# A change to a kernel

A Trainium2 kernel in Tile for eight cores. Each change is traced through the code before it is run; then its result is given, and at the end why.

## The inputs

From the reference program:

~~~python
kernel_name = 'mk_hybrid_d1_jaxref_r4_0cd301'
~~~

The reference program's inputs, by name, type and shape, before any split over the cores:

~~~text
L0_attn_a_x: bfloat16 [8, 512, 256]
L0_attn_a_w_qkv: bfloat16 [768, 256]
L0_attn_a_w_proj: bfloat16 [256, 256]
L0_attn_b_in_proj_weight: bfloat16 [768, 256]
L0_attn_b_in_proj_bias: bfloat16 [768]
L0_attn_b_rel_pos_keys: bfloat16 [33, 256]
L0_attn_b_out_w: bfloat16 [256, 256]
L0_attn_b_out_b: bfloat16 [256]
L0_ffn_Wq: bfloat16 [256, 256]
L0_ffn_bq: bfloat16 [256]
L0_ffn_Wk: bfloat16 [256, 256]
L0_ffn_bk: bfloat16 [256]
L0_ffn_Wv: bfloat16 [256, 256]
L0_ffn_bv: bfloat16 [256]
L0_ffn_Wo: bfloat16 [256, 256]
L0_ffn_bo: bfloat16 [256]
L0_ffn_router_w: bfloat16 [256, 1]
L0_ffn_router_b: bfloat16 [1]
L0_ffn_W1: bfloat16 [4, 256, 1024]
L0_ffn_b1: bfloat16 [4, 1024]
L0_ffn_W2: bfloat16 [4, 1024, 256]
L0_ffn_b2: bfloat16 [4, 256]
L0_ffn_ln1_g: bfloat16 [256]
L0_ffn_ln1_b: bfloat16 [256]
L0_ffn_ln2_g: bfloat16 [256]
L0_ffn_ln2_b: bfloat16 [256]
~~~

## The kernel

This version passes the check below. Lines that stand in the diff are not repeated here, as marked.

~~~python
import concourse.bass as bass
import concourse.tile as tile
from concourse import mybir
F32 = mybir.dt.float32
F16 = mybir.dt.float16
BF = mybir.dt.bfloat16
I32 = mybir.dt.int32
ACTF = mybir.ActivationFunctionType
# ... lines 9 to 15 stand in the diff
    return ap.rearrange("p (h d) -> p h d", d=16)
def flat(ap):
    return ap.rearrange("p a b -> p (a b)")
class Net:
    def __init__(self, tc, ins, outs):
        self.tc, self.nc = tc, tc.nc
        self.ins = {k[3:]: v[tuple(slice(None) for _ in v.shape)] for k, v in ins.items()}
        self.out = outs[0][:, :, :]
    def mm_tile(self, shape, dtype=F32):
        return self.psum.tile(shape, dtype, name="mm", tag="mm", bufs=2)
    def load(self):
        nc, c, ins = self.nc, self.const, self.ins
# ... lines 28 to 34 stand in the diff
        nc.sync.dma_start(out=self.xb[1][:], in_=xin[1])
        nc.scalar.dma_start(out=self.wa_nat[:, 4:6], in_=wsrc[:, 4:6])
        nc.sync.dma_start(out=self.xb[2][:], in_=xin[2])
        nc.sync.dma_start(out=self.xb[3][:], in_=xin[3])
        self.wpa_nat = c.tile([128, 2, 256], BF, name="wpa_nat")
        nc.sync.dma_start(out=self.wpa_nat[:], in_=ins["attn_a_w_proj"].rearrange("(i p) c -> p i c", p=128))
        self.wf_nat = {}
        for n in "qkv":
            t = c.tile([128, 2, 256], BF, name="wf" + n)
            nc.sync.dma_start(out=t[:], in_=ins["ffn_W" + n].rearrange("(i p) o -> p i o", p=128))
            self.wf_nat[n] = t
        ib = ins["attn_b_in_proj_bias"].unsqueeze(0)
        self.brow = c.tile([1, 4, 256], BF, name="brow")
        for k, src in enumerate((ins["ffn_bq"].unsqueeze(0), ins["ffn_bk"].unsqueeze(0), ib[:, 0:256], ib[:, 256:512])):
            nc.sync.dma_start(out=self.brow[:, k, :], in_=src)
        def bc(name, src, n=256):
            t = c.tile([128, n], BF, name=name)
            nc.sync.dma_start(out=t[:], in_=src.partition_broadcast(128))
            return t
        self.bvf = bc("bvf", ins["ffn_bv"])
        self.wof = c.tile([128, 4, 256], BF, name="wof")
        nc.gpsimd.memset(self.wof[:], 0.0)
        src = ins["ffn_Wo"].rearrange("(i j d) o -> j d i o", i=4, j=4, d=16)
        for j in range(4):
            nc.sync.dma_start(out=self.wof[32 * j:32 * j + 16, :, :], in_=src[j])
        nc.sync.dma_start(out=self.wof[16:17, 0, :], in_=ins["ffn_bo"].unsqueeze(0))
        self.g1 = bc("g1", ins["ffn_ln1_g"])
        self.b1n = bc("b1n", ins["ffn_ln1_b"])
        self.rw = bc("rw", ins["ffn_router_w"].rearrange("a b -> (a b)"))
        self.rb = bc("rb", ins["ffn_router_b"], 1)
        self.b1nat = c.tile([32, 128], BF, name="b1nat")
        nc.sync.dma_start(out=self.b1nat[:], in_=ins["ffn_b1"].rearrange("e (f p) -> (e f) p", p=128))
        self.b2row = c.tile([1, 4, 256], BF, name="b2row")
        nc.sync.dma_start(out=self.b2row[:], in_=ins["ffn_b2"].unsqueeze(0))
        self.w1 = c.tile([128, 4, 2, 1024], BF, name="w1")
        self.w2 = c.tile([128, 4, 8, 256], BF, name="w2")
        for e in range(4):
            nc.sync.dma_start(out=self.w1[:, e], in_=ins["ffn_W1"][e].rearrange("(a p) f -> p a f", p=128))
# ... lines 73 to 79 stand in the diff
        self.bvb = bc("bvb", ins["attn_b_in_proj_bias"][512:768])
        self.rel_nat = c.tile([33, 4, 32], BF, name="rel_nat")
        nc.gpsimd.memset(self.rel_nat[:], 0.0)
        for h in range(4):
            nc.sync.dma_start(out=self.rel_nat[:, h, 0:16], in_=ins["attn_b_rel_pos_keys"][:, 0:16])
        self.ob_row_src = ins["attn_b_out_b"].unsqueeze(0)
    def consts(self):
        nc, c = self.nc, self.const
        self.id_bf = c.tile([128, 128], BF, name="id_bf")
        self.id_h = c.tile([128, 128], F16, name="id_h")
        for t in (self.id_bf, self.id_h):
            nc.vector.memset(t[:], 0.0)
            nc.gpsimd.affine_select(out=t[:], in_=t[:], pattern=[[-1, 128]], compare_op=ALU.not_equal, fill=1.0, base=0, channel_multiplier=1)
        self.tri = c.tile([128, 128], BF, name="tri")
        nc.vector.memset(self.tri[:], 1.0)
# ... lines 95 to 101 stand in the diff
        self.eps = c.tile([128, 1], F32, name="eps")
        nc.vector.memset(self.eps[:], 1e-5)
        self.mhalf = c.tile([128, 1], F32, name="mhalf")
        nc.vector.memset(self.mhalf[:], -0.5)
        self.c512 = c.tile([128, 1], F32, name="c512")
        nc.vector.memset(self.c512[:], 512e-14)
    def transposed(self, nat, i0):
        ps = self.mm_tile([128, 2, 256], BF)
        for a in range(2):
            for i in range(2):
                self.nc.tensor.transpose(ps[:, a, i * 128:(i + 1) * 128], nat[:, i0 + i, a * 128:(a + 1) * 128], self.id_bf[:])
        return ps
    def padded_qk(self, nat, i0, name, copy):
        nc = self.nc
        w = self.const.tile([128, 2, 16, 32], BF, name=name)
        nc.vector.memset(w[:], 0.0)
        ps = self.transposed(nat, i0)
        for a in range(2):
            copy(w[:, a, :, 0:16], heads(ps[:, a]))
        return w
    def plain_v(self, nat, name):
        w = self.const.tile([128, 2, 256], BF, name=name)
        ps = self.transposed(nat, 4)
        self.nc.vector.tensor_copy(w[:], ps[:])
# ... lines 126 to 132 stand in the diff
        wo = c.tile([128, 4, 256], BF, name=name)
        ps = self.mm_tile([128, 4, 256], BF)
        for i in range(4):
            for a in range(2):
                nc.tensor.transpose(ps[:, i, a * 128:(a + 1) * 128], flat(npad[:, a, 4 * i:4 * i + 4, :]), self.id_bf[:])
        nc.vector.tensor_copy(wo[:], ps[:])
        if bias is not None:
            nc.sync.dma_start(out=wo[16:17, 0, :], in_=bias)
        return wo
    def prep_a(self):
        nc = self.nc
        self.wq_a = self.padded_qk(self.wa_nat, 0, "wq_a", nc.vector.tensor_copy)
        self.wk_a = self.padded_qk(self.wa_nat, 2, "wk_a", nc.scalar.copy)
        self.wv_a = self.plain_v(self.wa_nat, "wv_a")
    def prep_ffn(self):
        nc, c = self.nc, self.const
        self.wo_a = self.padded_out_proj(self.wpa_nat, "wo_a", None)
        self.wq_f = c.tile([128, 2, 16, 32], BF, name="wq_f")
        self.wk_f = c.tile([128, 2, 16, 32], BF, name="wk_f")
        for t, n in ((self.wq_f, "q"), (self.wk_f, "k")):
            nc.gpsimd.memset(t[:], 0.0)
# ... lines 154 to 160 stand in the diff
        for w in range(4):
            for i in range(4):
                nc.tensor.matmul(ps[:, w * 4 + i:w * 4 + i + 1], lhsT=flat(bpad[:, w, 4 * i:4 * i + 4, :]), rhs=self.ones_row[:, 0:1], start=True, stop=True)
        self.bcol = c.tile([128, 4, 4], F32, name="bcol")
        nc.vector.tensor_copy(self.bcol[:], ps[:].rearrange("p (w i) -> p w i", i=4))
    def prep_moe(self):
        nc, c = self.nc, self.const
        ps = self.mm_tile([128, 32], BF)
        nc.tensor.transpose(ps[:], self.b1nat[:], self.id_bf[0:32, 0:32])
        b1c = c.tile([128, 4, 8], BF, name="b1c")
        nc.vector.tensor_copy(b1c[:], ps[:].rearrange("p (e f) -> p e f", f=8))
        self.nb1 = c.tile([128, 4, 8], F32, name="nb1")
        nc.vector.tensor_scalar(self.nb1[:], b1c[:], -1.0, None, ALU.mult)
        self.crow = c.tile([1, 4, 256], F16, name="crow")
        for e in range(4):
            ps = self.mm_tile([1, 256])
            for f in range(8):
                nc.tensor.matmul(ps[:], lhsT=b1c[:, e, f:f + 1], rhs=self.w2[:, e, f, :], start=f == 0, stop=f == 7)
            nc.vector.tensor_tensor(self.crow[:, e, :], ps[:], self.b2row[:, e, :], ALU.add)
    def prep_b(self):
        nc, c = self.nc, self.const
        self.wq_b = self.padded_qk(self.wb_nat, 0, "wq_b", nc.vector.tensor_copy)
        self.wk_b = self.padded_qk(self.wb_nat, 2, "wk_b", nc.vector.tensor_copy)
        self.wv_b = self.plain_v(self.wb_nat, "wv_b")
# ... lines 185 to 218 stand in the diff
        mv, r = self.stats(src)
        self.nc.vector.tensor_scalar(dst, src, mv[:, 0:1], r[:], ALU.subtract, ALU.mult)
# ... lines 221 to 229 stand in the diff
        ps = self.mm_tile([128, 2, 128], F16)
        for a in range(2):
# ... lines 232 to 242 stand in the diff
                    nc.tensor.matmul(ps[:, i, :], lhsT=flat(w[:, a, 4 * i:4 * i + 4, :]), rhs=xT[:, a, :], start=a == 0, stop=a == 1)
            if b is None:
                if n == "k":
                    nc.scalar.copy(dst[:], ps[:])
# ... lines 247 to 256 stand in the diff
        if bv is None:
            nc.vector.tensor_copy(va[:, :, 0:16], heads(ps[:]))
# ... lines 259 to 269 stand in the diff
            nc.scalar.activation(l[:], l[:], ACTF.Exp, scale=-1.0)
            nc.vector.tensor_tensor(OT[:], o[:], l[:], ALU.mult)
        else:
            nc.scalar.activation(l[:], ssh[:], ACTF.Ln, scale=1.0 + 512e-8, bias=self.c512[:])
            nc.scalar.activation(l[:], l[:], ACTF.Exp, scale=-1.0)
            nc.vector.scalar_tensor_tensor(ssh[:], ssh[:], 1e-6, vs8[:].unsqueeze(2).to_broadcast([128, 4, 128]), ALU.add, ALU.mult)
# ... lines 276 to 303 stand in the diff
        ps = self.mm_tile([128, 256])
# ... lines 305 to 363 stand in the diff
        nc.vector.tensor_copy(ki[:], key[:])
        nc.vector.tensor_copy(kf[:], ki[:])
        nc.vector.tensor_tensor(up[:], kf[:], key[:], ALU.is_gt)
        nc.vector.tensor_tensor(ki[:], kf[:], up[:], ALU.subtract)
        nc.vector.tensor_single_scalar(ki[:], ki[:], 3, ALU.bitwise_and)
        msk = sm.tile([128, 4], F32, name="msk")
        for e in range(4):
# ... lines 371 to 500 stand in the diff
        tc.sbuf_pool(name="const", bufs=1) as const,
# ... lines 502 to 509 stand in the diff
        net.run()
~~~

## The check

Each version is built for the chip and then run in the instruction-level simulator with its race detector on. The run must end, and the outputs must be finite and agree with the reference within bounds. A version can fail by a data race, a semaphore race, a deadlock, NaN or inf, wrong values, a read of memory that it has not written, or a refusal by the build. The simulator fills memory that was never written with NaN and refuses most reads of bytes that still belong to an earlier tile. Tile gives a tile its slot at its first write; tiles of one tag take their slots in the order in which the code first writes them, while other ready work may be reordered; a deadlock over slots is found when the kernel is built.

## Change 1, to the kernel above

~~~diff
--- before.py
+++ after.py
@@ -9,7 +9,7 @@
 ALU = mybir.AluOpType
 GROUPS = [list(range(8))]
 NT = 4
-BIG = float(2 ** 20)
+SEL = 128.0
 def input_shard_spec():
     return {"L0_attn_a_x": (("core_a", "core_b", "hbm"), None, None)}
 def heads(ap):
@@ -28,7 +28,7 @@
         xin = ins["attn_a_x"][0].rearrange("(i p) f -> i p f", p=128)
         self.x = [c.tile([128, 256], F32, name=f"x{t}") for t in range(NT)]
         self.xb = [c.tile([128, 256], BF, name=f"xb{t}") for t in range(NT)]
-        self.wa_nat = c.tile([128, 6, 256], BF, name="wa_nat")
+        self.wa_nat = c.tile([128, 6, 256], BF, name="wa_nat", tag="w_nat")
         wsrc = ins["attn_a_w_qkv"].rearrange("(i p) c -> p i c", p=128)
         nc.sync.dma_start(out=self.xb[0][:], in_=xin[0])
         nc.scalar.dma_start(out=self.wa_nat[:, 0:4], in_=wsrc[:, 0:4])
@@ -73,7 +73,7 @@
             nc.sync.dma_start(out=self.w2[:, e], in_=ins["ffn_W2"][e].rearrange("(a p) f -> p a f", p=128))
         self.g2 = bc("g2", ins["ffn_ln2_g"])
         self.b2n = bc("b2n", ins["ffn_ln2_b"])
-        self.wb_nat = c.tile([128, 6, 256], BF, name="wb_nat")
+        self.wb_nat = c.tile([128, 6, 256], BF, name="wb_nat", tag="w_nat")
         nc.sync.dma_start(out=self.wb_nat[:], in_=ins["attn_b_in_proj_weight"].rearrange("(i p) c -> p i c", p=128))
         self.wpb_nat = c.tile([128, 2, 256], BF, name="wpb_nat")
         nc.sync.dma_start(out=self.wpb_nat[:], in_=ins["attn_b_out_w"].rearrange("(i p) c -> p i c", p=128))
@@ -95,7 +95,7 @@
         nc.gpsimd.affine_select(out=self.tri[:], in_=self.tri[:], pattern=[[1, 128]], compare_op=ALU.is_ge, fill=0.0, base=0, channel_multiplier=-1)
         self.ones_row = c.tile([1, 128], BF, name="ones_row")
         nc.vector.memset(self.ones_row[:], 1.0)
-        self.zrow = c.tile([1, 512], BF, name="zrow")
+        self.zrow = c.tile([128, 128], BF, name="zrow")
         nc.vector.memset(self.zrow[:], 0.0)
         self.ones_col = c.tile([128, 1], F16, name="ones_col")
         nc.vector.memset(self.ones_col[:], 1.0)
@@ -126,7 +126,7 @@
         return w
     def padded_out_proj(self, nat, name, bias):
         nc, c = self.nc, self.const
-        npad = c.tile([128, 2, 16, 32], BF, name=name + "_np")
+        npad = c.tile([128, 2, 16, 32], BF, name="npad", tag="npad")
         nc.gpsimd.memset(npad[:], 0.0)
         for a in range(2):
             nc.vector.tensor_copy(npad[:, a, :, 0:16], heads(nat[:, a]))
@@ -154,7 +154,7 @@
             for a in range(2):
                 nc.vector.tensor_copy(t[:, a, :, 0:16], heads(self.wf_nat[n][:, a]))
         self.wv_f = self.wf_nat["v"]
-        bpad = c.tile([1, 4, 16, 32], BF, name="bpad")
+        bpad = self.act.tile([1, 4, 16, 32], BF, name="bpad", tag="every", bufs=2)
         nc.gpsimd.memset(bpad[:], 0.0)
         nc.vector.tensor_copy(bpad[:, :, :, 0:16], self.brow[:].rearrange("p w (h d) -> p w h d", d=16))
         ps = self.mm_tile([128, 16])
@@ -185,34 +185,32 @@
         self.wo_b = self.padded_out_proj(self.wpb_nat, "wo_b", self.ob_row_src)
         ps = self.mm_tile([128, 34], BF)
         nc.tensor.transpose(ps[:, 0:33], self.rel_nat[:].rearrange("r h d -> r (h d)"), self.id_bf[0:33, 0:33])
-        blk = c.tile([128, 4], BF, name="blk")
-        nc.gpsimd.memset(blk[:], 1.0)
-        nc.gpsimd.affine_select(out=blk[:], in_=blk[:], pattern=[[-32, 4]], compare_op=ALU.is_ge, fill=0.0, base=0, channel_multiplier=1)
-        nc.gpsimd.affine_select(out=blk[:], in_=blk[:], pattern=[[32, 4]], compare_op=ALU.is_ge, fill=0.0, base=31, channel_multiplier=-1)
-        self.relb = c.tile([128, 4, 15], BF, name="relb")
-        nc.vector.tensor_tensor(self.relb[:], ps[:, 9:24].unsqueeze(1).to_broadcast([128, 4, 15]), blk[:].unsqueeze(2).to_broadcast([128, 4, 15]), ALU.mult)
-        self.ohf = c.tile([128, 16, 8, 16], BF, name="ohf")
-        nc.gpsimd.memset(self.ohf[:], 0.0)
-        nc.gpsimd.affine_select(out=self.ohf[:], in_=self.ohf[:], pattern=[[-8, 16], [-1, 8], [0, 16]], compare_op=ALU.not_equal, fill=1.0, base=0, channel_multiplier=1)
-        e16 = c.tile([128, 8, 16], BF, name="e16")
-        nc.gpsimd.memset(e16[:], 0.0)
-        nc.gpsimd.affine_select(out=e16[:], in_=e16[:], pattern=[[0, 8], [-1, 16]], compare_op=ALU.not_equal, fill=1.0, base=0, channel_multiplier=1)
-        self.mkr = c.tile([128, 4, 128], BF, name="mkr")
-        ev = e16[:].rearrange("p t n -> p (t n)")
-        for i in range(4):
-            nc.vector.tensor_scalar(self.mkr[:, i, :], ev, -BIG, None, ALU.mult)
-        self.mkl = c.tile([128, 128], BF, name="mkl")
-        nc.vector.memset(self.mkl[:], 0.0)
-        nc.vector.tensor_scalar(self.mkl[0:16, :], ev[0:16, :], -1.0, 1.0, ALU.mult, ALU.add)
+        rT = c.tile([128, 15], F16, name="rT")
+        nc.vector.tensor_copy(rT[:], ps[:, 9:24])
+        self.relk = c.tile([128, 8, 8, 16], F16, name="relk")
+        for t in range(8):
+            nc.gpsimd.tensor_copy(self.relk[:, t], rT[:, 7 - t:15 - t].unsqueeze(2).to_broadcast([128, 8, 16]))
+        sel = c.tile([128, 8, 16], F32, name="sel")
+        for j in range(4):
+            sl = slice(32 * j, 32 * j + 32)
+            nc.vector.tensor_copy(sel[sl], self.id_h[sl, 32 * j + 16:32 * j + 32].unsqueeze(1).to_broadcast([32, 8, 16]))
+        self.bsel = []
+        for w in (2, 3):
+            t = c.tile([128, 4, 128], F32, name=f"bsel{w}")
+            for i in range(4):
+                nc.vector.tensor_scalar(t[:, i], sel[:].rearrange("p t n -> p (t n)"), SEL, self.bcol[:, w, i:i + 1], ALU.mult, ALU.add)
+            self.bsel.append(t)
+        self.selb = c.tile([128, 1], F32, name="selb")
+        nc.vector.memset(self.selb[:], -0.25 * SEL * SEL)
     def stats(self, src):
         nc = self.nc
         st = self.small.tile([128, 6], F32, name="st")
         mv = self.small.tile([128, 2], F32, name="mv")
-        ve = self.small.tile([128, 1], F32, name="ve")
         r = self.small.tile([128, 1], F32, name="rstd")
         nc.vector.bn_stats(st[:], src)
         nc.vector.bn_aggr(mv[:], st[:])
-        nc.gpsimd.tensor_add(ve[:], mv[:, 1:2], self.eps[:])
+        ve = self.small.tile([128, 1], F32, name="ve")
+        nc.vector.tensor_scalar(ve[:], mv[:, 1:2], 1e-5, None, ALU.add)
         nc.gpsimd.tensor_tensor(r[:], ve[:], self.mhalf[:], ALU.pow)
         return mv, r
     def ln_plain(self, src, dst):
@@ -221,9 +219,8 @@
     def ln_affine(self, src, dst, g, b):
         nc = self.nc
         mv, r = self.stats(src)
-        nc.vector.tensor_scalar(dst, src, mv[:, 0:1], r[:], ALU.subtract, ALU.mult)
-        nc.gpsimd.tensor_mul(dst, dst, g[:])
-        nc.gpsimd.tensor_add(dst, dst, b[:])
+        nc.vector.scalar_tensor_tensor(dst, src, mv[:, 0:1], g[:], ALU.subtract, ALU.mult)
+        nc.vector.scalar_tensor_tensor(dst, dst, r[:], b[:], ALU.mult, ALU.add)
     def to_feature(self, src, name):
         nc = self.nc
         xT = self.act.tile([128, 2, 128], F16, name=name, bufs=3)
@@ -232,11 +229,18 @@
             nc.tensor.transpose(ps[:, a, :], src[:, a * 128:(a + 1) * 128], self.id_h[:])
         nc.vector.tensor_copy(xT[:], ps[:])
         return xT
-    def qkv(self, xT, wq, wk, wv, bq, bk, bv, tag):
+    def new_va(self, tag, n):
+        out = []
+        for t in range(n):
+            va = self.const.tile([128, 16, 32], F16, name=f"va_{tag}{t}")
+            self.nc.gpsimd.memset(va[:, :, 16:32], 1.0)
+            out.append(va)
+        return out
+    def qkv(self, xT, wq, wk, wv, bq, bk, bv, tag, va, bufs):
         nc = self.nc
         outs = []
         for w, b, n in ((wk, bk, "k"), (wq, bq, "q")):
-            dst = self.act.tile([128, 4, 128], F16, name=n + "T", tag=n + tag, bufs=4)
+            dst = self.act.tile([128, 4, 128], F16, name=n + "T", tag=n + tag, bufs=bufs)
             ps = self.mm_tile([128, 4, 128])
             for i in range(4):
                 for a in range(2):
@@ -247,10 +251,8 @@
                 else:
                     nc.vector.tensor_copy(dst[:], ps[:])
             else:
-                nc.vector.tensor_tensor(dst[:], ps[:], b.unsqueeze(2).to_broadcast([128, 4, 128]), ALU.add)
+                nc.vector.tensor_tensor(dst[:], ps[:], b, ALU.add)
             outs.append(dst)
-        va = self.act.tile([128, 16, 32], F16, name="va", tag="v" + tag, bufs=4)
-        nc.gpsimd.memset(va[:], 1.0)
         ps = self.mm_tile([128, 256])
         for a in range(2):
             nc.tensor.matmul(ps[:], lhsT=xT[:, a, :], rhs=wv[:, a, :], start=a == 0, stop=a == 1)
@@ -259,11 +261,14 @@
         else:
             nc.vector.tensor_tensor(va[:, :, 0:16], heads(ps[:]), heads(bv[:]), ALU.add)
         return outs[1], outs[0], va
-    def normalise(self, o, vs8):
+    def normalise(self, o, part, vs8):
         nc = self.nc
         OT = self.act.tile([128, 4, 128], F16, name="OT", bufs=2)
         ssh = self.wk.tile([128, 4, 128], F32, name="ssh")
         l = self.wk.tile([128, 4, 128], F32, name="lnS")
+        if part is not None:
+            nc.vector.tensor_tensor(part[:], part[:], o[:], ALU.add)
+            o = part
         nc.vector.stream_shuffle(ssh[:], o[:], [16] * 32)
         if vs8 is None:
             nc.scalar.activation(l[:], ssh[:], ACTF.Ln)
@@ -276,28 +281,33 @@
             nc.vector.tensor_tensor(ssh[:], o[:], ssh[:], ALU.add)
             nc.vector.tensor_tensor(OT[:], ssh[:], l[:], ALU.mult)
         return OT
-    def attend(self, qT, kTs, vas, diag):
-        nc = self.nc
+    def sums_tile(self):
         o = self.psum.tile([128, 4, 128], F32, name="o", tag="o", bufs=2)
-        nc.tensor.matmul(o[:].rearrange("p i c -> p (i c)"), lhsT=self.zrow[:, 0:128], rhs=self.zrow[:], start=True, stop=False, skip_group_check=True)
-        n = len(kTs)
-        for kt in range(n):
+        first = self.nc.tensor.matmul(o[:, 0, 0:1], lhsT=self.zrow[0:32, :], rhs=self.zrow[0:32, 0:1], start=True, stop=False, skip_group_check=True)
+        return o, lambda mm: self.behind(mm, first)
+    def behind(self, mm, first):
+        self.tc.add_manual_dep(mm.ins, first.ins.name, mybir.DependencyInfo(mybir.DependencyClass.NoSync, mybir.DependencyReason.DATA), reason="bank order")
+    def attend(self, qT, kv, diag=None):
+        nc = self.nc
+        o, gate = self.sums_tile()
+        n = len(kv)
+        for kt, (kT, va) in enumerate(kv):
             for jp in range(2):
                 s = self.psum.tile([128, 2, 4, 128], F32, name="s", tag="s", bufs=2)
                 for i in range(4):
                     for h in range(2):
                         j = 2 * jp + h
-                        sl = slice(32 * j, 32 * j + 16)
-                        nc.tensor.matmul(s[:, h, i, :], lhsT=kTs[kt][sl, i, :], rhs=qT[sl, i, :], start=True, stop=True)
+                        sl = slice(32 * j, 32 * j + 32)
+                        gate(nc.tensor.matmul(s[:, h, i, :], lhsT=kT[sl, i, :], rhs=qT[sl, i, :], start=True, stop=True))
                 p = self.pp.tile([128, 2, 4, 128], BF, name="p")
                 nc.scalar.activation(p[:], s[:], ACTF.Exp, scale=0.25)
-                if diag and kt == n - 1:
+                if diag == kt:
                     pv = p[:].rearrange("p h i c -> p (h i) c")
                     nc.vector.tensor_tensor(pv, pv, self.tri[:].unsqueeze(1).to_broadcast([128, 8, 128]), ALU.mult)
                 for i in range(4):
                     for h in range(2):
                         j = 2 * jp + h
-                        nc.tensor.matmul(o[32 * j:32 * j + 32, i, :], lhsT=vas[kt][:, 4 * i + j, :], rhs=p[:, h, i, :], start=False, stop=kt == n - 1, skip_group_check=True)
+                        nc.tensor.matmul(o[32 * j:32 * j + 32, i, :], lhsT=va[:, 4 * i + j, :], rhs=p[:, h, i, :], start=False, stop=kt == n - 1, skip_group_check=True)
         return o
     def proj_tok(self, OT, wo):
         nc = self.nc
@@ -305,59 +315,174 @@
         for i in range(4):
             nc.tensor.matmul(ps[:], lhsT=OT[:, i, :], rhs=wo[:, i, :], start=i == 0, stop=i == 3)
         return ps
-    def stage_a(self):
-        nc = self.nc
-        q, k, v = [], [], []
+    def stage_a(self, ffn):
+        nc = self.nc
+        q, kv = [], []
+        vas = self.new_va("a", NT)
         for t in range(NT):
             nc.vector.tensor_copy(self.x[t][:], self.xb[t][:])
             xn = self.act.tile([128, 256], F16, name="xn", bufs=3)
             self.ln_plain(self.x[t][:], xn[:])
             xT = self.to_feature(xn, "xT")
-            a, b, c = self.qkv(xT, self.wq_a, self.wk_a, self.wv_a, None, None, None, "a")
-            q.append(a), k.append(b), v.append(c)
+            a, b, c = self.qkv(xT, self.wq_a, self.wk_a, self.wv_a, None, None, None, "a", vas[t], 4)
+            q.append(a), kv.append((b, c))
         vs8 = self.const.tile([128, 4], F32, name="vs8")
         def vsum():
             ps = self.mm_tile([128, 4])
             for i in range(4):
                 for t in range(NT):
-                    nc.tensor.matmul(ps[:, i:i + 1], lhsT=flat(v[t][:, 4 * i:4 * i + 4, :]), rhs=self.ones_col[:], start=t == 0, stop=t == NT - 1)
+                    nc.tensor.matmul(ps[:, i:i + 1], lhsT=flat(vas[t][:, 4 * i:4 * i + 4, :]), rhs=self.ones_col[:], start=t == 0, stop=t == NT - 1)
             nc.vector.tensor_scalar(vs8[:], ps[:], 1e-8, None, ALU.mult)
-        vsum()
         for t in range(NT):
-            o = self.attend(q[t], k[:t + 1], v[:t + 1], True)
+            o = self.attend(q[t], kv[:t + 1], diag=t)
             if t == 0:
+                vsum()
                 self.prep_ffn()
-            OT = self.normalise(o, vs8)
+            OT = self.normalise(o, None, vs8)
             ps = self.proj_tok(OT, self.wo_a)
             nc.vector.tensor_tensor(self.x[t][:], self.x[t][:], ps[:], ALU.add)
-            self.ffn_pre(t)
-    def ffn_start(self):
-        self.fq, self.fk, self.fv, self.src = [], [], [], []
-    def ffn_pre(self, t):
-        nc = self.nc
-        src = self.act.tile([128, 256], F32, name="src", bufs=4)
-        self.ln_plain(self.x[t][:], src[:])
-        srch = self.act.tile([128, 256], F16, name="xn", bufs=3)
+            ffn.pre(t)
+            if t >= 1:
+                ffn.partial(t - 1)
+    def a2a(self, dst, src, stream):
+        with self.tc.collective(replica_groups=GROUPS, shared_outs=[dst[:]], sems=1, stream=stream) as cc:
+            (recv,) = cc.sems
+            inc = cc.remote_dma_broadcast_einops(dst[:], src[:], remote_sem=recv, rearrange="R (S n) f -> S (R n) f")
+            cc.wait_inc(recv, inc, acquire=[dst[:]])
+    def b_send(self, g):
+        snd = self.act.tile([128, 256], F16, name="bsnd", bufs=4)
+        self.ln_plain(self.x[g][:], snd[:])
+        rcv = self.act.tile([128, 256], F16, name="brcv", bufs=4)
+        self.a2a(rcv, snd, "fwd")
+        self.brcv[g] = rcv
+    def b_group(self, g):
+        nc = self.nc
+        xT = self.to_feature(self.brcv[g], "xT")
+        qT, kT, va = self.qkv(xT, self.wq_b, self.wk_b, self.wv_b, self.bsel[0][:], self.bsel[1][:], self.bvb, "b", self.vab[g], 2)
+        o, gate = self.sums_tile()
+        for jp in range(2):
+            s = self.psum.tile([128, 2, 4, 128], F32, name="s", tag="s", bufs=2)
+            first = []
+            for h in range(2):
+                sl = slice(32 * (2 * jp + h), 32 * (2 * jp + h) + 32)
+                first.append(nc.tensor.matmul(s[:, h, 0, 0:1], lhsT=self.zrow[sl, :], rhs=self.zrow[sl, 0:1], start=True, stop=False, skip_group_check=True))
+                gate(first[h])
+            for i in range(4):
+                for h in range(2):
+                    j = 2 * jp + h
+                    sl = slice(32 * j, 32 * j + 32)
+                    self.behind(nc.tensor.matmul(s[:, h, i, :], lhsT=kT[sl, i, :], rhs=qT[sl, i, :], start=False, stop=False, skip_group_check=True), first[h])
+            for t in range(8):
+                for h in range(2):
+                    j = 2 * jp + h
+                    sl = slice(32 * j, 32 * j + 16)
+                    c = slice(16 * t, 16 * t + 16)
+                    nc.tensor.matmul(s[:, h, :, c], lhsT=flat(self.relk[sl, t]), rhs=qT[sl, :, c], start=False, stop=t == 7, skip_group_check=True)
+            p = self.pp.tile([128, 2, 4, 128], BF, name="p")
+            nc.scalar.activation(p[:], s[:], ACTF.Exp, scale=0.25, bias=self.selb[:])
+            for i in range(4):
+                for h in range(2):
+                    j = 2 * jp + h
+                    nc.tensor.matmul(o[32 * j:32 * j + 32, i, :], lhsT=va[:, 4 * i + j, :], rhs=p[:, h, i, :], start=False, stop=True, skip_group_check=True)
+        OT = self.normalise(o, None, None)
+        ps = self.proj_tok(OT, self.wo_b)
+        snd = self.act.tile([128, 256], F16, name="csnd", bufs=2)
+        nc.vector.tensor_copy(snd[:], ps[:])
+        rcv = self.act.tile([128, 256], F16, name="crcv", bufs=4)
+        self.a2a(rcv, snd, "ret")
+        nc.vector.tensor_tensor(self.x[g][:], self.x[g][:], rcv[:], ALU.add)
+    def out_send(self, t):
+        nc, tc = self.nc, self.tc
+        mine = self.act.tile([128, 256], BF, name="mine", bufs=4)
+        nc.vector.tensor_copy(mine[:], self.x[t][:])
+        every = self.act.tile([128, 8, 256], BF, name="every", bufs=2)
+        with tc.collective(replica_groups=GROUPS, shared_outs=[every[:]], sems=1, stream="fwd") as cc:
+            (recv,) = cc.sems
+            inc = cc.remote_dma_broadcast_einops(every[:], mine[:], remote_sem=recv, repeat="R p f -> S p R f")
+            cc.wait_inc(recv, inc, acquire=[every[:]])
+        o = self.out.rearrange("r (i p) f -> i p r f", p=128)[t]
+        nc.sync.dma_start(out=o[:, 0:4], in_=every[:, 0:4])
+        nc.scalar.dma_start(out=o[:, 4:8], in_=every[:, 4:8])
+    def run(self):
+        self.nc.scalar.preload_act_table_set("natural_log_exp_and_others")
+        self.load()
+        self.consts()
+        self.prep_a()
+        f1, f2 = Ffn(self, "f"), Ffn(self, "g")
+        self.stage_a(f1)
+        self.prep_moe()
+        self.vab = self.new_va("b", NT)
+        self.prep_b()
+        self.brcv = {}
+        f2.new_va()
+        f1.partial(NT - 2)
+        def later(t):
+            self.b_group(t)
+            f2.pre(t)
+            if len(f2.order) < NT:
+                f2.partial(len(f2.order) - 1)
+        f1.rest(self.b_send, later)
+        f2.rest(self.out_send, lambda t: None)
+class Ffn:
+    def __init__(self, net, tag):
+        self.n, self.tag = net, tag
+        self.order, self.q, self.kv, self.src, self.part = [], {}, {}, {}, {}
+        self.vas = None
+    def new_va(self):
+        if self.vas is None:
+            self.vas = self.n.new_va(self.tag, NT)
+    def pre(self, t):
+        n, nc = self.n, self.n.nc
+        self.new_va()
+        src = n.act.tile([128, 256], F32, name="src", bufs=8)
+        n.ln_plain(n.x[t][:], src[:])
+        srch = n.act.tile([128, 256], F16, name="xn", bufs=3)
         nc.gpsimd.tensor_copy(srch[:], src[:])
-        xT = self.to_feature(srch, "xT")
-        a, b, c = self.qkv(xT, self.wq_f, self.wk_f, self.wv_f, self.bcol[:, 0], self.bcol[:, 1], self.bvf, "f")
-        self.fq.append(a), self.fk.append(b), self.fv.append(c), self.src.append(src)
-    def ffn_post(self, t, o):
-        nc = self.nc
-        OT = self.normalise(o, None)
-        ps = self.proj_tok(OT, self.wof)
+        xT = n.to_feature(srch, "xT")
+        bc = [n.bcol[:, w].unsqueeze(2).to_broadcast([128, 4, 128]) for w in range(2)]
+        a, b, c = n.qkv(xT, n.wq_f, n.wk_f, n.wv_f, bc[0], bc[1], n.bvf, "f", self.vas[t], 8)
+        self.q[t], self.kv[t], self.src[t] = a, (b, c), src
+        self.order.append(t)
+    def partial(self, idx):
+        n, nc = self.n, self.n.nc
+        t = self.order[idx]
+        o = n.attend(self.q[t], [self.kv[k] for k in self.order[:idx + 1]])
+        part = n.act.tile([128, 4, 128], F32, name="part", bufs=3)
+        nc.vector.tensor_copy(part[:], o[:])
+        self.part[t] = part
+    def rest(self, tail, later):
+        n = self.n
+        seq = [(self.order[i], self.order[i + 1:]) for i in range(NT - 2, -1, -1)] + [(self.order[-1], self.order)]
+        pend, done = None, None
+        for t, ks in seq:
+            o = n.attend(self.q[t], [self.kv[k] for k in ks])
+            if pend is not None:
+                self.moe(*pend)
+                tail(pend[0])
+                if done is not None:
+                    later(done)
+                done = pend[0]
+            pend = (t,) + self.post(t, o)
+        self.moe(*pend)
+        tail(pend[0])
+        later(done)
+        later(pend[0])
+    def post(self, t, o):
+        n, nc = self.n, self.n.nc
+        OT = n.normalise(o, self.part.get(t), None)
+        ps = n.proj_tok(OT, n.wof)
         r1 = self.src[t]
         nc.vector.tensor_tensor(r1[:], r1[:], ps[:], ALU.add)
-        xm = self.act.tile([128, 256], F32, name="xm", bufs=3)
-        self.ln_affine(r1[:], xm[:], self.g1, self.b1n)
-        xmh = self.act.tile([128, 256], F16, name="xn", bufs=3)
+        xm = n.act.tile([128, 256], F32, name="xm", bufs=3)
+        n.ln_affine(r1[:], xm[:], n.g1, n.b1n)
+        xmh = n.act.tile([128, 256], F16, name="xn", bufs=3)
         nc.vector.tensor_copy(xmh[:], xm[:])
-        xmT = self.to_feature(xmh, "xmT")
-        sm = self.small
+        xmT = n.to_feature(xmh, "xmT")
+        sm = n.small
         key = sm.tile([128, 1], F32, name="key")
-        junk = self.wk.tile([128, 256], F32, name="junk")
-        nc.vector.tensor_tensor_reduce(junk[:], xm[:], self.rw[:], 1.0, 0.0, ALU.mult, ALU.add, accum_out=key[:])
-        nc.vector.tensor_scalar(key[:], key[:], self.rb[:, 0:1], None, ALU.add)
+        junk = n.wk.tile([128, 256], F32, name="junk")
+        nc.vector.tensor_tensor_reduce(junk[:], xm[:], n.rw[:], 1.0, 0.0, ALU.mult, ALU.add, accum_out=key[:])
+        nc.vector.tensor_scalar(key[:], key[:], n.rb[:, 0:1], None, ALU.add)
         ki = sm.tile([128, 1], I32, name="ki")
         kf = sm.tile([128, 1], F32, name="kf")
         up = sm.tile([128, 1], F32, name="up")
@@ -371,130 +496,24 @@
             nc.vector.tensor_scalar(msk[:, e:e + 1], ki[:], float(e), None, ALU.is_equal)
         return xm, xmT, msk
     def moe(self, t, xm, xmT, msk):
-        nc = self.nc
+        n, nc = self.n, self.n.nc
         for e in range(4):
-            h = self.hp.tile([128, 8, 128], F16, name="h")
+            h = n.hp.tile([128, 8, 128], F16, name="h")
             for fh in range(2):
-                ps = self.mm_tile([128, 4, 128])
+                ps = n.mm_tile([128, 4, 128])
                 for f4 in range(4):
                     f = fh * 4 + f4
                     for a in range(2):
-                        nc.tensor.matmul(ps[:, f4, :], lhsT=self.w1[:, e, a, f * 128:(f + 1) * 128], rhs=xmT[:, a, :], start=a == 0, stop=a == 1)
-                nc.vector.tensor_tensor(h[:, fh * 4:fh * 4 + 4, :], ps[:], self.nb1[:, e, fh * 4:fh * 4 + 4].unsqueeze(2).to_broadcast([128, 4, 128]), ALU.max)
-            ps = self.mm_tile([128, 256])
-            nc.tensor.matmul(ps[:], lhsT=self.ones_row[:], rhs=self.crow[:, e, :], start=True, stop=False)
+                        nc.tensor.matmul(ps[:, f4, :], lhsT=n.w1[:, e, a, f * 128:(f + 1) * 128], rhs=xmT[:, a, :], start=a == 0, stop=a == 1)
+                nc.vector.tensor_tensor(h[:, fh * 4:fh * 4 + 4, :], ps[:], n.nb1[:, e, fh * 4:fh * 4 + 4].unsqueeze(2).to_broadcast([128, 4, 128]), ALU.max)
+            ps = n.mm_tile([128, 256])
+            nc.tensor.matmul(ps[:], lhsT=n.ones_row[:], rhs=n.crow[:, e, :], start=True, stop=False)
             for f in range(8):
-                nc.tensor.matmul(ps[:], lhsT=h[:, f, :], rhs=self.w2[:, e, f, :], start=False, stop=f == 7)
+                nc.tensor.matmul(ps[:], lhsT=h[:, f, :], rhs=n.w2[:, e, f, :], start=False, stop=f == 7)
             nc.vector.scalar_tensor_tensor(xm[:], ps[:], msk[:, e:e + 1], xm[:], ALU.mult, ALU.add)
-        y = self.act.tile([128, 256], F32, name="y", bufs=2)
-        self.ln_affine(xm[:], y[:], self.g2, self.b2n)
-        nc.gpsimd.tensor_add(self.x[t][:], self.x[t][:], y[:])
-    def ffn(self, tail, extra):
-        pend = None
-        fk, fv, fq = self.fk, self.fv, self.fq
-        for t in range(NT):
-            o = self.attend(fq[t], fk, fv, False)
-            if pend is not None:
-                self.moe(*pend)
-                tail(pend[0])
-                extra(pend[0])
-            pend = (t,) + self.ffn_post(t, o)
-        self.moe(*pend)
-        tail(pend[0])
-        extra(pend[0])
-    def a2a(self, dst, src, stream):
-        with self.tc.collective(replica_groups=GROUPS, shared_outs=[dst[:]], sems=1, stream=stream) as cc:
-            (recv,) = cc.sems
-            inc = cc.remote_dma_broadcast_einops(dst[:], src[:], remote_sem=recv, rearrange="R (S n) f -> S (R n) f")
-            cc.wait_inc(recv, inc, acquire=[dst[:]])
-    def b_send(self, g):
-        snd = self.act.tile([128, 256], F16, name="bsnd", bufs=4)
-        self.ln_plain(self.x[g][:], snd[:])
-        rcv = self.act.tile([128, 256], F16, name="brcv", bufs=4)
-        self.a2a(rcv, snd, "fwd")
-        self.brcv.append(rcv)
-    def b_group(self, g):
-        nc = self.nc
-        xT = self.to_feature(self.brcv[g], "xT")
-        qT, kT, va = self.qkv(xT, self.wq_b, self.wk_b, self.wv_b, self.bcol[:, 2], self.bcol[:, 3], self.bvb, "b")
-        ps = self.mm_tile([128, 16, 15])
-        for i in range(4):
-            nc.tensor.matmul(ps[:, 4 * i:4 * i + 4, :], lhsT=qT[:, i, :], rhs=self.relb[:], start=True, stop=True)
-        rel = self.wk.tile([128, 16, 15], F16, name="rel")
-        nc.vector.tensor_copy(rel[:], ps[:])
-        ps = self.mm_tile([128, 128])
-        for t in range(8):
-            w = self.wk.tile([128, 16, 8], F16, name="relw", bufs=3)
-            nc.gpsimd.tensor_copy(w[:], rel[:, :, 7 - t:15 - t])
-            nc.tensor.matmul(ps[:, t * 16:(t + 1) * 16], lhsT=flat(w[:]), rhs=self.id_h[:, t * 16:(t + 1) * 16], start=True, stop=True)
-        c = self.wk.tile([128, 128], F16, name="crel")
-        nc.vector.tensor_copy(c[:], ps[:])
-        o = self.psum.tile([128, 4, 128], F32, name="o", tag="o", bufs=2)
-        for jp in range(2):
-            s = self.psum.tile([128, 2, 4, 128], F32, name="s", tag="s", bufs=2)
-            for h in range(2):
-                nc.tensor.matmul(s[:, h].rearrange("p i c -> p (i c)"), lhsT=self.mkl[:], rhs=self.mkr[:].rearrange("p i c -> p (i c)"), start=True, stop=False, skip_group_check=True)
-            for i in range(4):
-                for h in range(2):
-                    nc.tensor.matmul(s[:, h, i, :], lhsT=self.ohf[:, 4 * i + 2 * jp + h].rearrange("p s n -> p (s n)"), rhs=c[:], start=False, stop=False, skip_group_check=True)
-            for i in range(4):
-                for h in range(2):
-                    j = 2 * jp + h
-                    sl = slice(32 * j, 32 * j + 16)
-                    nc.tensor.matmul(s[:, h, i, :], lhsT=kT[sl, i, :], rhs=qT[sl, i, :], start=False, stop=True, skip_group_check=True)
-            p = self.pp.tile([128, 2, 4, 128], BF, name="p")
-            nc.scalar.activation(p[:], s[:], ACTF.Exp, scale=0.25)
-            for i in range(4):
-                for h in range(2):
-                    j = 2 * jp + h
-                    nc.tensor.matmul(o[32 * j:32 * j + 32, i, :], lhsT=va[:, 4 * i + j, :], rhs=p[:, h, i, :], start=True, stop=True)
-        OT = self.normalise(o, None)
-        ps = self.proj_tok(OT, self.wo_b)
-        snd = self.act.tile([128, 256], F16, name="csnd", bufs=2)
-        nc.vector.tensor_copy(snd[:], ps[:])
-        rcv = self.act.tile([128, 256], F16, name="crcv", bufs=4)
-        self.a2a(rcv, snd, "ret")
-        nc.gpsimd.tensor_add(self.x[g][:], self.x[g][:], rcv[:])
-        self.ffn_pre(g)
-    def out_send(self, t):
-        nc, tc = self.nc, self.tc
-        mine = self.act.tile([128, 256], BF, name="mine", bufs=4)
-        nc.vector.tensor_copy(mine[:], self.x[t][:])
-        every = self.act.tile([128, 8, 256], BF, name="every", bufs=4)
-        with tc.collective(replica_groups=GROUPS, shared_outs=[every[:]], sems=1, stream="fwd") as cc:
-            (recv,) = cc.sems
-            inc = cc.remote_dma_broadcast_einops(every[:], mine[:], remote_sem=recv, repeat="R p f -> S p R f")
-            cc.wait_inc(recv, inc, acquire=[every[:]])
-        o = self.out.rearrange("r (i p) f -> i p r f", p=128)[t]
-        nc.sync.dma_start(out=o[:, 0:4], in_=every[:, 0:4])
-        nc.scalar.dma_start(out=o[:, 4:8], in_=every[:, 4:8])
-    def run(self):
-        nop = lambda t: None
-        self.nc.scalar.preload_act_table_set("natural_log_exp_and_others")
-        self.load()
-        self.consts()
-        self.prep_a()
-        self.ffn_start()
-        self.stage_a()
-        self.prep_moe()
-        self.prep_b()
-        self.brcv = []
-        queue = []
-        fk, fv, fq, src = self.fk, self.fv, self.fq, self.src
-        def extra(t):
-            if t >= 1:
-                self.with_lists(lambda: self.b_group(t - 1))
-            if t == NT - 1:
-                self.with_lists(lambda: self.b_group(t))
-        self.next_lists = ([], [], [], [])
-        self.ffn(self.b_send, extra)
-        self.fq, self.fk, self.fv, self.src = self.next_lists
-        self.ffn(self.out_send, nop)
-    def with_lists(self, f):
-        keep = (self.fq, self.fk, self.fv, self.src)
-        self.fq, self.fk, self.fv, self.src = self.next_lists
-        f()
-        self.fq, self.fk, self.fv, self.src = keep
+        y = n.act.tile([128, 256], F32, name="y", bufs=2)
+        n.ln_affine(xm[:], y[:], n.g2, n.b2n)
+        nc.vector.tensor_tensor(n.x[t][:], n.x[t][:], y[:], ALU.add)
 def kernel(tc, ins, outs):
     net = Net(tc, ins, outs)
     with (
@@ -502,8 +521,8 @@
         tc.sbuf_pool(name="act", bufs=1) as act,
         tc.sbuf_pool(name="small", bufs=6) as small,
         tc.sbuf_pool(name="wk", bufs=2) as wk,
-        tc.sbuf_pool(name="pp", bufs=3) as pp,
-        tc.sbuf_pool(name="hp", bufs=2) as hp,
+        tc.sbuf_pool(name="pp", bufs=6) as pp,
+        tc.sbuf_pool(name="hp", bufs=3) as hp,
         tc.psum_pool(name="psum", bufs=1) as psum,
     ):
         net.const, net.act, net.small, net.wk, net.pp, net.hp, net.psum = const, act, small, wk, pp, hp, psum
~~~

### Trace

1. The hunks, in order.
- `BIG` becomes `SEL = 128.0`.
- `wa_nat` and `wb_nat` share tag `w_nat`, one slot of 3072 bytes per partition.
- `zrow` goes from `[1, 512]` to `[128, 128]`.
- `npad` gets one tag for both output projections; `bpad` moves to the `act` tag `every`.
- `prep_b` drops `blk`, `ohf`, `mkr` and `mkl` for `rT`, `relk`, `sel`, `bsel` and `selb`.
- `stats` and `ln_affine` move work to the Vector engine.
- `va` tiles become constants; `qkv` takes `va` and `bufs`.
- `normalise` takes `part`.
- `sums_tile` and `behind` replace the whole-bank zero matmul, and scores contract over 32 rows.
- `Ffn` splits attention into `partial` and `rest`, with `part` bufs 3 and q, k and src bufs 8.
- `b_group` masks through the padding rows.
- `every` drops to 2 slots, `pp` rises to 6 and `hp` to 3.

2. `w_nat`. The write of `wb_nat` in `load` needs every reader of `wa_nat` finished, and those are the transposes in `prep_a`. Does `prep_a` need anything behind that DMA? It needs `id_bf`, `mm` banks and the two early `wa_nat` loads on the scalar queue. None depends on a load after `wb_nat`, so there is no cycle.

3. `npad` and `bpad`. `npad` is used in `prep_ffn` and again in `prep_b`; its transposes end the first use. `bpad` takes 4·16·32·2 = 4096 bytes, and `every` takes 8·256·2 = 4096. `bpad` is last read by the 16 bias matmuls, which need nothing from a collective. Both close.

4. `zrow` and written bits in `attend`. `first` writes `o[:, 0, 0:1]` with `start=True`, K=32, M=128. By the Trainium skill's PSUM page this clears bits over the whole 2 KiB bank in all four quadrants and sets column 0. Are the other 511 columns ever summed onto stale data? The first `va` matmul on each `o[32*j:32*j+32, i, :]` finds its bits clear and overwrites; column 0 adds to zero. For kt = 1 and later the bits are set, so it accumulates. All 16 (i, j) blocks are written, so every column that is read has been written.

5. Could a `va` matmul for i = 1..3, which shares no byte with `first`, be placed before it? `gate` puts each score matmul behind `first`, the exponential reads `s`, and the `va` matmul reads `p`. That chain passes through ScalarE. It also separates the K=32 row tile from the K=128 writes in the same bank.

6. K grows from 16 to 32 rows. Rows 32j+16 to 32j+31 of `qT` and `kT` come from zero-padded weights, plus zeros of `bcol` because `bpad` is memset. Stage A adds no bias. The extra products are therefore 0. Bank `h` of `s` only receives row tile j = 2jp+h, so no two row tiles meet in a bank.

7. `b_group` banks. `first[h]` uses `zrow[sl]`, the same row tile j, and clears bank h. All four score matmuls are `behind` it and together write 4·128 = 512 columns. The eight relative matmuls write `s[:, h, :, c]`, 4·16 columns each, overlapping the scores. With bits followed, overwrite then add gives the sum in either order.

8. Masking values. `sel` at row 32j+16+n has 1 in column t·16+n, since `id_h[sl, 32*j+16:32*j+32]` is a diagonal block. `bsel` is 128·sel + `bcol[:, w]`, with w=2 for q and w=3 for k, matching the order in `brow`. Equal n gives 128·128 = 16384 plus the score. Then 0.25·16384 − 4096 = 0, so the score remains. Unequal n gives exp(−4096 + small) = 0. Does 16384 cost accuracy? The fp32 spacing there is 2^-9, times 0.25 about 0.0005, which is small. 128 is exact in F16.

9. Relative term. `rT` holds relative columns 9 to 23, so index 7 is offset 0. `relk[:, t, s, n] = rT[:, 7 - t + s]`: t=0 takes 7..14, t=3 takes 4..11, t=7 takes 0..7. The old code used `rel[:, :, 7 - t:15 - t]` the same way. The output is key by query; `lhsT` is `[16, 128]` and `rhs` `[16, 4, 16]`, legal shapes. The scale 0.25 applies as before.

10. `va` constants. GpSimd writes columns 16:32 and `qkv` writes 0:16 before any read. Names `va_a`, `va_f`, `va_g` and `va_b` with t give 16 distinct tiles. `vsum` now follows the first `attend` but still precedes the first `normalise`.

11. Split attention. For order 0..3, `partial(idx)` covers keys `order[:idx+1]` and `rest` covers `order[i+1:]`; t=3 takes all keys with no part. No maximum is subtracted, so numerators and sums add. For f2 the order is 2, 1, 0, 3, with `partial` 0, 1, 2 called while the length is below 4.

12. Is `part` with 3 slots enough? `stage_a` calls `partial` 0, 1, 2, and `run` calls `f1.partial(NT - 2)`, index 2 again. That makes a fourth tile. The third was replaced in the dictionary and has no reader, so its slot frees after its copy, and slots come from a free pool. The repeat holds the same value. In `f1.rest`, post(2) and post(1) come before `f2.partial(0)`, so a slot is free while part 0 is live. This duplicate is wasteful, and it would hurt only under strict rotation.

13. The `o` tag, 2 slots. `rest` holds one `o` while `later` runs `b_group` and `f2.partial`. Those use the other slot one after the other, each released by `normalise` or the `part` copy. q, k and src use 4+4 = 8 slots. `qb` and `kb` have 2, consumed inside each `b_group`.

14. Collectives. `every` is reused on the third `out_send` after the first one's two output DMAs; `shared_outs` and `acquire` name the tile to the framework. All cores issue the same order.

15. Space, bytes per partition: const about 104704, act 72192, small 1728, wk 10240, pp 12288, hp 6144, total 207296. The Trainium skill's SBUF page gives about 208 KiB usable, leaving about 5,500. PSUM: mm 2, o 2, s 4 banks, 8 in all.

16. LayerNorm. (src − mean)·g, then ·r + b, equals the old form; the epsilon 1e-5 is now an immediate. Operands are SBUF and start at partition 0.

17. No step leads to a failure. The riskiest new access is the start-false write to `o` and `s` after a one-column clear, closed by `gate` and `behind`. The doubled `partial` is the remaining doubt. The forecast is a pass.

Verdict before the run: it passes the check (chance of passing: 75 in 100).

### Result

The version passed the check.

## Why change 1 passed

A near version deadlocked:

~~~text
concourse.bass_interp.DeadlockException: Deadlock detected!
Tile o_2845 (needed by I-2873, InstMatmult from kernel.py::375) is waiting for a slot of tag 'o' (without tag= or offset=, a tile's tag is its name) of pool 'psum' (bufs=1); all of that tag's slots are held by o_2506.
If the tiles on a line above must be live at the same time, raise bufs= for their tag or give some of them another tag.
Core 0, ins I-2874, InstMatmult from kernel.py::375 deadlocked waiting for instruction I-2873, InstMatmult from kernel.py::375 to start in instruction I-2874
[cut]
~~~

From that version to this one (the hunks that bear on the fault; 6 others are left out):

~~~diff
--- before.py
+++ after.py
@@ -23,5 +23,5 @@
         self.out = outs[0][:, :, :]
     def mm_tile(self, shape, dtype=F32):
-        return self.psum.tile(shape, dtype, name="mm", tag="mm", bufs=3)
+        return self.psum.tile(shape, dtype, name="mm", tag="mm", bufs=2)
     def load(self):
         nc, c, ins = self.nc, self.const, self.ins
@@ -282,7 +282,13 @@
             nc.vector.tensor_tensor(OT[:], ssh[:], l[:], ALU.mult)
         return OT
+    def sums_tile(self):
+        o = self.psum.tile([128, 4, 128], F32, name="o", tag="o", bufs=2)
+        first = self.nc.tensor.matmul(o[:, 0, 0:1], lhsT=self.zrow[0:32, :], rhs=self.zrow[0:32, 0:1], start=True, stop=False, skip_group_check=True)
+        return o, lambda mm: self.behind(mm, first)
+    def behind(self, mm, first):
+        self.tc.add_manual_dep(mm.ins, first.ins.name, mybir.DependencyInfo(mybir.DependencyClass.NoSync, mybir.DependencyReason.DATA), reason="bank order")
     def attend(self, qT, kv, diag=None):
         nc = self.nc
-        o = self.psum.tile([128, 4, 128], F32, name="o", tag="o", bufs=1)
+        o, gate = self.sums_tile()
         n = len(kv)
         for kt, (kT, va) in enumerate(kv):
@@ -354,12 +360,17 @@
         xT = self.to_feature(self.brcv[g], "xT")
         qT, kT, va = self.qkv(xT, self.wq_b, self.wk_b, self.wv_b, self.bsel[0][:], self.bsel[1][:], self.bvb, "b", self.vab[g], 2)
-        o = self.psum.tile([128, 4, 128], F32, name="o", tag="o", bufs=1)
+        o, gate = self.sums_tile()
         for jp in range(2):
             s = self.psum.tile([128, 2, 4, 128], F32, name="s", tag="s", bufs=2)
+            first = []
+            for h in range(2):
+                sl = slice(32 * (2 * jp + h), 32 * (2 * jp + h) + 32)
+                first.append(nc.tensor.matmul(s[:, h, 0, 0:1], lhsT=self.zrow[sl, :], rhs=self.zrow[sl, 0:1], start=True, stop=False, skip_group_check=True))
+                gate(first[h])
             for i in range(4):
                 for h in range(2):
                     j = 2 * jp + h
                     sl = slice(32 * j, 32 * j + 32)
-                    nc.tensor.matmul(s[:, h, i, :], lhsT=kT[sl, i, :], rhs=qT[sl, i, :], start=True, stop=False, skip_group_check=True)
+                    self.behind(nc.tensor.matmul(s[:, h, i, :], lhsT=kT[sl, i, :], rhs=qT[sl, i, :], start=False, stop=False, skip_group_check=True), first[h])
             for t in range(8):
                 for h in range(2):
~~~

The risky place is `rest`. `o = n.attend(...)` fills an `o` tile, then `later(done)` runs `b_group`, which needs another, and only afterwards does `post(t, o)` read the first.

The near version gave both `bufs=1`. In the last trip `self.order[-1]` has no `part`, so the first reader of its `o` is `stream_shuffle(ssh[:], o[:], ...)`. That `ssh` follows `b_group`'s `ssh` in code order, and tiles of one tag are first written in that order. `b_group`'s `ssh` needs `b_group`'s own `o`, so each waits on the other.

The message agrees: o_2845, needed by I-2873, a matmul, finds the only slot held by o_2506. The last printed hunk starts at line 354 of the near version with `b_group`'s `to_feature` call; counting on through the lines as this version prints them, line 375 is `b_group`'s `va` matmul into `o`, so o_2845 is `b_group`'s tile. The message gives no line for o_2506; that it is the last attention's follows from the code order above, since that is the `o` which cannot be read before `b_group`'s.

Trips with a `part` escape, because `tensor_tensor(part[:], part[:], o[:], ALU.add)` frees `o` without a new slot.

`sums_tile` with `bufs=2` keeps this version right: `b_group` and `f2.partial` take the second slot in turn. Its bank comes from `mm`: 3 + 1 + 4 = 8 banks before, 2 + 2 + 4 = 8 after. The deciding rule is the slot rule of the check's text, with the code's order; the message confirms the missing slot.

The trace in hindsight. The forecast was right. Step 13 decided it: "`rest` holds one `o` while `later` runs `b_group` and `f2.partial`", with the other slot used in turn. It did not name the `ssh` order that makes one slot fatal.

The byte total of 207296 and the eight banks recount exactly.

Step 12's doubt, the duplicate `f1.partial(NT - 2)` against three `part` slots, is settled by the pass. That step leaned on slots coming from a free pool, and step 14 on the framework ordering reuse of `every`; the pass found no race there, and the chip was not run.

To carry over. When a PSUM tile stays live across a callback that allocates the same tag, count the slots live together, and check whether the held tile's first reader needs a slot that the callback's tiles must be given first.
